# A change to a kernel

A Trainium2 kernel in raw Bass. Each change is traced through the code before it is run; then its result is given, and at the end why.

## The inputs

From the reference program:

~~~python
kernel_name = 'mk_audio_tower_d1_tok_audfeat512_r4_4b8731'
~~~

The reference program's inputs, by name, type and shape:

~~~text
x: float32 [32, 375, 128]
L0_tok_W: float32 [128, 128]
L0_tok_b: float32 [128]
L0_attn_Wu: float32 [384, 128]
L0_attn_bu: float32 [384]
L0_attn_Wv: float32 [384, 128]
L0_attn_bv: float32 [384]
L0_attn_Wo: float32 [128, 384]
L0_attn_bo: float32 [128]
L0_attn_Wp: float32 [128, 1]
L0_attn_bp: float32 [128]
L0_attn_Wl: float32 [3, 128, 128]
L0_attn_bl: float32 [3, 128]
L0_attn_Wr: float32 [384, 128]
L0_attn_br: float32 [384]
L0_ffn_Wg: float32 [128, 8]
L0_ffn_bg: float32 [8]
L0_ffn_W1: float32 [8, 128, 512]
L0_ffn_b1: float32 [8, 512]
L0_ffn_W2: float32 [8, 512, 128]
L0_ffn_b2: float32 [8, 128]
~~~

## The kernel

This version passes the check below. Parts that the changes do not touch are left out, as marked.

~~~python
from contextlib import ExitStack
import concourse.bass as bass
from concourse import mybir
F32 = mybir.dt.float32
F32R = mybir.dt.float32r
I32 = mybir.dt.int32
U32 = mybir.dt.uint32
ALU = mybir.AluOpType
ACT = mybir.ActivationFunctionType
P = 128
B, L, D = 32, 375, 128
K = 128
LO = L - K + 1
HALF = LO // 2
NB = 2
TOK = NB * LO
T = B // NB
PAIRS = T // 2
CH = 384
MC = CH // P
NE, FF = 8, 512
FC = FF // P
# ... lines 23 to 29 stand in the diff
def build(nc, x, feat, mats, cols, rows, b1, w1, w2, out):
    h_dram = nc.dram_tensor("h_dram", [T, P, TOK], F32).ap()
    xn_dram = nc.dram_tensor("xn_dram", [T, P, 2, TOK], F32).ap()
    u_dram = nc.dram_tensor("u_dram", [T, P, MC, TOK], F32).ap()
    lag_dram = nc.dram_tensor("lag_dram", [CH, LAGS], F32).ap()
    o_dram = nc.dram_tensor("o_dram", [CH, B, LO], F32).ap()
    comb_dram = nc.dram_tensor("comb_dram", [2, NE * GROUPS, HALF], F32).ap()
    with ExitStack() as ctx:
        def sem(name):
            return ctx.enter_context(nc.semaphore(name))
        def in_sbuf(stack):
            return lambda name, shape, dt=F32: stack.enter_context(nc.sbuf_tensor(name, shape, dt))
        bank = [ctx.enter_context(nc.psum_tensor(f"bank{i}", [P, 512], F32)) for i in range(8)]
        sb = in_sbuf(ctx)
# ... lines 44 to 46 left out
        centre = sb("centre", [P, P])
        mean_mat = sb("mean_mat", [P, P])
        ident = sb("ident", [P, P])
        row_mean = sb("row_mean", [1, P])
        eps_col = sb("eps_col", [P, 1])
# ... lines 52 to 75 stand in the diff
        ee = [fb(f"ee{s}", [P, NB, LO - 1]) for s in range(2)]
        sc = [fb(f"sc{s}", [P, NB, L]) for s in range(2)]
        ht = [fb(f"ht{s}", [P, TOK]) for s in range(2)]
        sq1 = [fb(f"sq1{s}", [P, TOK]) for s in range(2)]
        lnv1 = [fb(f"lnv1{s}", [P, TOK]) for s in range(2)]
        y01 = [fb(f"y01{s}", [P, TOK]) for s in range(2)]
        ys1 = [fb(f"ys1{s}", [P, TOK]) for s in range(2)]
        nt1 = [fb(f"nt1{s}", [P, TOK]) for s in range(2)]
        xn1 = [fb(f"xn1{s}", [P, TOK]) for s in range(2)]
        hl1 = [fb(f"hl1{s}", [P, 2, TOK], F32R) for s in range(2)]
        first.close()
        second = ExitStack()
# ... lines 88 to 105 stand in the diff
        h2 = [sb(f"h2{s}", [P, TOK]) for s in range(2)]
        sq2 = sb("sq2", [P, TOK])
        lnv2 = sb("lnv2", [P, TOK])
        y02 = sb("y02", [P, TOK])
        ys2 = sb("ys2", [P, TOK])
        nt2 = sb("nt2", [P, TOK])
        xn2 = sb("xn2", [P, TOK])
        hl3 = [sb(f"hl3{s}", [P, 2, TOK], F32R) for s in range(2)]
# ... lines 114 to 118 left out
        gap = sb("gap", [HALF, GROUPS])
        ed = sb("ed", [HALF, GROUPS])
        es = sb("es", [HALF, GROUPS])
        pr = sb("pr", [HALF, 2, GROUPS])
        oh = sb("oh", [HALF, 2, GROUPS, NE])
# ... lines 124 to 129 stand in the diff
        scaled = [sb(f"scaled{r}", [P, TOK]) for r in range(2)]
        acc = [sb(f"acc{s}", [P, TOK]) for s in range(2)]
        mats_in, cols_in, feat_in = sem("mats_in"), sem("cols_in"), sem("feat_in")
        consts = sem("consts")
        iota_done = sem("iota_done")
        z_done, tau_done, coef_steps = sem("z_done"), sem("tau_done"), sem("coef_steps")
        fold_mm, fold_hi, fold_lo = sem("fold_mm"), sem("fold_hi"), sem("fold_lo")
        lag_h, lag_sq, lag_ms, lag_rms = sem("lag_h"), sem("lag_sq"), sem("lag_ms"), sem("lag_rms")
        lag_add, lag_inv, lag_g, lag_mm = sem("lag_add"), sem("lag_inv"), sem("lag_g"), sem("lag_mm")
        lag_out, lag_stored = sem("lag_out"), sem("lag_stored")
        x_in = [sem(f"x_in{s}") for s in range(2)]
        conv_steps, conv_done = sem("conv_steps"), sem("conv_done")
        h_done, xc_done, sq_done, var_done = sem("h_done"), sem("xc_done"), sem("sq_done"), sem("var_done")
        ln_done, y0_done, ys_done = sem("ln_done"), sem("y0_done"), sem("ys_done")
        nt_done, w_done, xn_done = sem("nt_done"), sem("w_done"), sem("xn_done")
        hi_done, lo_done = sem("hi_done"), sem("lo_done")
        stored1 = [sem(f"stored1{s}") for s in range(2)]
        xn_in = [sem(f"xn_in{s}") for s in range(2)]
        uv_mm, uv_act = sem("uv_mm"), sem("uv_act")
# ... lines 149 to 158 stand in the diff
        nt2_done, w2s, xn2_done, hi2, lo2 = (sem(n) for n in ("nt2_done", "w2s", "xn2_done", "hi2", "lo2"))
        gate_mm, gate_steps, gap_exp, comb_done, combT, cT_done = (
            sem(n) for n in ("gate_mm", "gate_steps", "gap_exp", "comb_done", "combT", "cT_done"))
        comb_stored = [sem(f"comb_stored{s}") for s in range(2)]
        cb_in = [sem(f"cb_in{s}") for s in range(2)]
# ... lines 164 to 170 stand in the diff
            return col_sb[:, c:c + 1]
        block = ctx.enter_context(nc.Block())
        @block.sync
        def _(sp):
# ... lines 175 to 181 stand in the diff
            sp.dma_start(featT[:], feat).then_inc(feat_in, 16)
            for s in range(2):
                sp.dma_start(xt[s][:], x[:, NB * s:NB * s + NB, :]).then_inc(x_in[s], 16)
            sp.wait_ge(lag_out, MC)
            sp.dma_start(lag_dram.rearrange("(m p) n -> p m n", p=P), lag_sb[:]).then_inc(lag_stored, 16)
            def tokens(i, more):
                for s in range(2):
                    t = 2 * i + s
                    if more:
                        sp.wait_ge(conv_done, 2 * t + 2)
                        sp.dma_start(xt[s][:], x[:, bass.ds(NB * (t + 2), NB), :]).then_inc(x_in[s], 16)
                for s in range(2):
                    t = 2 * i + s
                    sp.wait_ge(h_done, H_CR + 2 * t + 2)
                    sp.dma_start(h_dram[bass.ds(t, 1)].rearrange("a p n -> (a p) n"), ht[s][:]).then_inc(stored1[s], 16)
                    sp.wait_ge(hi_done, t + 1)
                    sp.wait_ge(lo_done, t + 1)
                    sp.dma_start(xn_dram[bass.ds(t, 1)].rearrange("a p k n -> (a p) k n"), hl1[s][:].bitcast(F32)).then_inc(stored1[s], 16)
# ... lines 200 to 202 left out
            for s in range(2):
                sp.wait_ge(stored1[s], ST_CR + 32 * PAIRS)
            for s in range(2):
                sp.dma_start(hl2[s][:].bitcast(F32), xn_dram[s]).then_inc(xn_in[s], 16)
            def project(i, more):
                for s in range(2):
                    t = 2 * i + s
                    sp.wait_ge(uv_act, UV_CR + 7 * t + 3)
                    sp.dma_start(u_dram[bass.ds(t, 1)].rearrange("a p m n -> (a p) m n"), ut[s][:]).then_inc(u_stored[s], 16)
                    if more:
                        sp.wait_ge(uv_mm, 7 * t + 7)
                        sp.dma_start(hl2[s][:].bitcast(F32), xn_dram[bass.ds(t + 2, 1)].rearrange("a p k n -> (a p) k n")
                                     ).then_inc(xn_in[s], 16)
            with sp.Fori(0, PAIRS - 1) as i:
                project(i, True)
# ... lines 218 to 255 stand in the diff
                    sp.dma_start(oo[s][:, c].rearrange("p (b l) -> p b l", b=NB),
                                 o_dram[P * c:P * c + P, bass.ds(NB * t, NB), :]).then_inc(uoh_in[s], 16)
                sp.dma_start(hh[s][:], h_dram[bass.ds(t, 1)].rearrange("a p n -> (a p) n")).then_inc(uoh_in[s], 16)
            def spread_comb(t, s, i):
                if not (isinstance(t, int) and t < 2):
# ... lines 261 to 263 left out
                sp.wait_ge(comb_stored[s], 16 * i + 16)
                flat = bass.AP(comb_dram.tensor, comb_dram.offset + s * NE * TOK, [[0, P], [1, NE * TOK]])
# ... lines 266 to 271 stand in the diff
                    t = 2 * i + s
                    if load:
# ... lines 274 to 285 left out
            for s in range(2):
                sp.wait_ge(out_stored[s], 16 * PAIRS)
        @block.gpsimd
        def _(pool):
            pool.memset(mean_mat[:], 1.0 / D).then_inc(consts, 1)
            pool.memset(row_mean[:], 1.0 / D).then_inc(consts, 1)
            pool.memset(centre[:], -1.0 / D).then_inc(consts, 1)
            pool.memset(ident[:], 0.0).then_inc(consts, 1)
            pool.wait_ge(consts, 4)
            pool.affine_select(out=centre[:], in_=centre[:], compare_op=ALU.not_equal, fill=1.0 - 1.0 / D,
                               base=0, pattern=[[-1, P]], channel_multiplier=1).then_inc(consts, 1)
            pool.affine_select(out=ident[:], in_=ident[:], compare_op=ALU.not_equal, fill=1.0,
                               base=0, pattern=[[-1, P]], channel_multiplier=1).then_inc(consts, 1)
            pool.iota(idx_i[:], pattern=[[-1, LAGS]], base=LO - 1, channel_multiplier=0).then_inc(iota_done, 1)
# ... lines 300 to 318 stand in the diff
                        if not first:
                            pool.wait_ge(out_stored[s], 16 * i)
                        src = h2[s]
                    else:
# ... lines 323 to 336 stand in the diff
                pe.matmul(ps, w_hi_, a_hi, start=start, stop=False)
                pe.matmul(ps, w_hi_, a_lo, start=False, stop=False)
                return pe.matmul(ps, w_lo_, a_hi, start=False, stop=stop)
            pe.wait_ge(mats_in, 16)
            pe.wait_ge(feat_in, 16)
            pe.matmul(bank[0][:, 0:B], m(M_TOK, P), featT[:], start=True, stop=True).then_inc(z_done, 1)
# ... lines 343 to 349 left out
            for layer in range(4):
                pe.wait_ge(lag_sq, layer + 1)
                pe.matmul(bank[3][:, 0:LAGS], mean_mat[:], r_sq[:], start=True, stop=True).then_inc(lag_ms, 1)
# ... lines 353 to 376 left out
            pe.wait_ge(xn_done, XN_CR + T)
            pe.wait_ge(lag_out, MC)
            def project(i):
                for s in range(2):
# ... lines 381 to 383 left out
                    for c in range(MC):
                        pe.wait_ge(uv_act, 7 * t + c + 1)
                        split_product(bank[c][:, 0:TOK], uvg_hi[:, P * c:P * c + P], uvg_lo[:, P * c:P * c + P],
                                      hi, lo, True, True).then_inc(uv_mm, 1)
                    for q in range(GROUPS):
# ... lines 389 to 391 left out
                        pe.matmul(ps, th, uvg_hi[:, CH:2 * CH], start=True, stop=False)
                        pe.matmul(ps, th, uvg_lo[:, CH:2 * CH], start=False, stop=False)
                        pe.matmul(ps, tl, uvg_hi[:, CH:2 * CH], start=False, stop=True).then_inc(uv_mm, 1)
            with pe.Fori(0, PAIRS) as i:
# ... lines 396 to 427 stand in the diff
                    pe.wait_ge(cT_done, t)
                for c in range(MC):
                    mm = pe.matmul(ATT[:, 0:TOK], m(M_O + P * c, P), uu[s][:, c], start=c == 0, stop=c == MC - 1)
                mm.then_inc(att_done, 1)
            def prep_xc(t, s):
                pe.wait_ge(h2_done, t + 1)
                if not (isinstance(t, int) and t < 1):
                    pe.wait_ge(xn2_done, t)
# ... lines 436 to 442 stand in the diff
                gh, gl = uvg_hi[:, 2 * CH:UVG], uvg_lo[:, 2 * CH:UVG]
                for q in range(GROUPS):
                    th = hl3[s][:, 0, HALF * q:HALF * q + HALF]
                    tl = hl3[s][:, 1, HALF * q:HALF * q + HALF]
# ... lines 447 to 450 left out
                mm.then_inc(gate_mm, 1)
            def prep_turn(t):
# ... lines 453 to 459 stand in the diff
                if f == 0 and not (isinstance(t, int) and t == 0 and e < 2):
                    pe.wait_ge(scaled_done, NE * t + e - 1)
                w = slice(P * f, P * f + P)
# ... lines 463 to 508 stand in the diff
            act.activation(coef[:, 0], bank[0][:, 0:B], ACT.Sigmoid, bias=tok_bias[:], scale=0.1).then_inc(tau_done, 1)
            HU = UVG // 2
            for k in range(2):
                act.wait_ge(fold_mm, k + 1)
                act.activation(uvg_hi[:, k * HU:(k + 1) * HU], bank[1 + k][:, 0:HU], ACT.Copy).then_inc(fold_hi, 1)
            act.wait_ge(iota_done, 3)
            act.activation(r_h[:], idx_f[:], ACT.Identity, bias=col(C_BP), scale=col(C_WP)).then_inc(lag_h, 1)
            for layer in range(4):
                act.wait_ge(lag_h, layer + 1)
                act.activation(r_sq[:], r_h[:], ACT.Square).then_inc(lag_sq, 1)
                act.wait_ge(lag_ms, layer + 1)
                act.activation(r_rms[:], bank[3][:, 0:LAGS], ACT.Sqrt).then_inc(lag_rms, 1)
                if layer < 3:
                    act.wait_ge(lag_mm, layer + 1)
                    act.activation(r_h[:], bank[4][:, 0:LAGS], ACT.Identity, bias=col(C_BL + layer)).then_inc(lag_h, 1)
# ... lines 524 to 528 left out
            def norm1(i):
                for s in range(2):
                    t = 2 * i + s
                    act.wait_ge(conv_done, 2 * t + 2)
                    act.wait_ge(stored1[s], 32 * i + ST_CR)
                    for b in range(NB):
                        act.activation(ht[s][:, LO * b:LO * b + LO], sc[s][:, b, K - 1:L], ACT.Copy,
                                       scale=tn[s][:, 2, b:b + 1]).then_inc(h_done, 1)
# ... lines 537 to 540 left out
                for s in range(2):
# ... lines 542 to 544 left out
                    act.activation(lnv1[s][:], bank[2 + s][:, 0:TOK], ACT.Ln, bias=eps_col[:]).then_inc(ln_done, 1)
                    act.wait_ge(ln_done, t + 1)
                    act.activation(y01[s][:], lnv1[s][:], ACT.Exp, scale=-0.5).then_inc(y0_done, 1)
                    act.wait_ge(y0_done, t + 1)
                    act.activation(ys1[s][:], y01[s][:], ACT.Square).then_inc(ys_done, 1)
                for s in range(2):
                    t = 2 * i + s
                    act.wait_ge(xn_done, XN_CR + t + 1)
                    act.activation(hl1[s][:, 0], xn1[s][:], ACT.Copy, bias=1.0).then_inc(hi_done, 1)
            with act.Fori(0, PAIRS) as i:
                norm1(i)
            def project(i):
                for s in range(2):
                    t = 2 * i + s
                    act.wait_ge(u_stored[s], 16 * i + DMA_CR)
                    for c in range(MC):
                        act.wait_ge(uv_mm, 7 * t + c + 1)
                        act.activation(ut[s][:, c], bank[c][:, 0:TOK], ACT.Silu).then_inc(uv_act, 1)
                    for q in range(GROUPS):
                        act.wait_ge(uv_mm, 7 * t + 4 + q)
                        act.activation(V[:, q % 2, :, bass.ds(NB * t + q // 2, 1)].rearrange("p c a -> p (c a)"),
                                       bank[3 + q][0:HALF, 0:CH], ACT.Silu).then_inc(uv_act, 1)
# ... lines 567 to 592 stand in the diff
                act.activation(y02[:], lnv2[:], ACT.Exp, scale=-0.5).then_inc(y0s, 1)
                act.wait_ge(y0s, t + 1)
                act.activation(ys2[:], y02[:], ACT.Square).then_inc(yss, 1)
            def prep_hi(t, s):
                act.wait_ge(xn2_done, t + 1)
                if not (isinstance(t, int) and t < 2):
                    act.wait_ge(up_mm, NE * FC * (t - 1))
                act.activation(hl3[s][:, 0], xn2[:], ACT.Copy, bias=1.0).then_inc(hi2, 1)
            def prep_exp(t):
                act.wait_ge(gate_steps, 2 * t + 2)
                act.activation(ed[:], gap[:], ACT.Exp).then_inc(gap_exp, 1)
# ... lines 604 to 614 stand in the diff
                    j = NE * FC * t + k
# ... lines 616 to 622 stand in the diff
            prep_exp(0)
            tile(0, 0, True)
            tile(1, 1, True)
            with act.Fori(1, PAIRS - 1) as i:
                for s in range(2):
                    tile(2 * i + s, s, True)
            tile(T - 2, 0, True)
            tile(T - 1, 1, False)
# ... lines 631 to 637 stand in the diff
            dve.wait_ge(iota_done, 2)
            dve.tensor_copy(idx_f[:], idx_i[:]).then_inc(iota_done, 1)
            dve.tensor_copy(iota_e[0:P], iota_i[:])
            n = 1
            def step(ins):
                nonlocal n
                n += 1
                ins.then_inc(coef_steps, 1)
# ... lines 646 to 656 left out
            for k in range(2):
                dve.wait_ge(fold_hi, k + 1)
                dve.tensor_tensor(uvg_lo[:, k * HU:(k + 1) * HU], bank[1 + k][:, 0:HU],
                                  uvg_hi[:, k * HU:(k + 1) * HU].bitcast(F32), ALU.subtract).then_inc(fold_lo, 1)
            for layer in range(4):
                dve.wait_ge(lag_rms, layer + 1)
                dve.tensor_scalar(r_rms[:], r_rms[:], 1e-8, None, ALU.add).then_inc(lag_add, 1)
# ... lines 664 to 667 left out
            def conv(i):
                for s in range(2):
# ... lines 670 to 673 left out
                    for b in range(NB):
# ... lines 675 to 678 left out
                        dve.tensor_tensor_scan(sc[s][:, b, 0:K], tn[s][:, 0, b:b + 1].to_broadcast([P, K]),
                                               xt[s][:, b, 0:K], 0.0, ALU.mult, ALU.add).then_inc(conv_steps, 1)
# ... lines 681 to 685 left out
            def norm1(i):
# ... lines 687 to 697 left out
                for s in range(2):
                    t = 2 * i + s
                    dve.wait_ge(hi_done, t + 1)
                    dve.scalar_tensor_tensor(hl1[s][:, 1], xn1[s][:], 1.0, hl1[s][:, 0].bitcast(F32),
                                             ALU.add, ALU.subtract).then_inc(lo_done, 1)
            conv(0)
            with dve.Fori(1, PAIRS) as i:
                conv(i)
# ... lines 706 to 725 stand in the diff
                if not (isinstance(t, int) and t < 2):
# ... lines 727 to 737 stand in the diff
                dve.scalar_tensor_tensor(xn2[:], XC[:, 0:TOK], -0.5, nt2[:], ALU.mult, ALU.mult).then_inc(xn2_done, 1)
            def prep_lo(t, s):
                dve.wait_ge(hi2, t + 1)
                dve.scalar_tensor_tensor(hl3[s][:, 1], xn2[:], 1.0, hl3[s][:, 0].bitcast(F32), ALU.add, ALU.subtract
                                         ).then_inc(lo2, 1)
            G_A = 2
            route_steps, top_steps = sem("route_steps"), sem("top_steps")
            def prep_top(t):
                dve.wait_ge(gate_mm, t + 1)
                dve.tensor_copy(lg[:], ATT[0:HALF, 0:NE * GROUPS].rearrange("p (g e) -> p g e", e=NE)
                                ).then_inc(gate_steps, 1)
                dve.wait_ge(gate_steps, G_A * t + 1)
# ... lines 750 to 755 stand in the diff
                    dve.max_index(topi[:, g], top[:, g], lg[:, g]).then_inc(top_steps, 1)
                dve.tensor_tensor(gap[:], top[:, :, 1], top[:, :, 0], ALU.subtract).then_inc(gate_steps, 1)
            def prep_comb(t):
# ... lines 759 to 764 left out
                dve.tensor_scalar(es[:], ed[:], 1.0, None, ALU.add).then_inc(route_steps, 1)
# ... lines 766 to 768 left out
                dve.tensor_tensor(pr[:, 1], ed[:], pr[:, 0], ALU.mult).then_inc(route_steps, 1)
                for j in range(2):
                    dve.tensor_tensor(oh[:, j], iota_e[0:HALF], bc(topf[:, :, j]), ALU.is_equal).then_inc(route_steps, 1)
                dve.wait_ge(route_steps, S * t + 6)
                for j in range(2):
                    dve.tensor_tensor(oh[:, j], oh[:, j], bc(pr[:, j]), ALU.mult).then_inc(route_steps, 1)
# ... lines 775 to 777 left out
                dve.tensor_tensor(comb[:].rearrange("p e g -> p g e"), oh[:, 0], oh[:, 1], ALU.add).then_inc(comb_done, 1)
            def prep_turn(t):
                dve.wait_ge(combT, t + 1)
                dve.tensor_copy(cT[:], ATT[0:NE * GROUPS, 64:64 + HALF]).then_inc(cT_done, 1)
            def scale(t, e, s, i):
                dve.wait_ge(down_mm, NE * FC * t + FC * e + FC)
# ... lines 784 to 830 stand in the diff
    from concourse.bass_utils import run_bass_kernel_spmd as run
    a = {k: np.asarray(v) for k, v in inputs.items()}
# ... lines 833 to 857 left out
~~~

## The check

Each version is built for the chip and then run in the instruction-level simulator with its race detector on. The run must end, and the outputs must be finite and agree with the reference within bounds. A version can fail by a data race, a semaphore race, a deadlock, NaN or inf, wrong values, a read of memory that it has not written, or a refusal by the build. The simulator fills memory that was never written with NaN and refuses most reads of bytes that still belong to an earlier tile.

## Change 1, to the kernel above

~~~diff
--- before.py
+++ after.py
@@ -23,7 +23,11 @@
 GROUPS = TOK // HALF
 LN_EPS = 1e-5
 SKEW = LO + HALF
-LAGS = 2 * LO
+LAGS = 512
+Q = 64
+QG = 4
+GR = CH // QG
+IT, GI = NE, GR // NE
 M_TOK, M_L0, M_R, M_UVG, M_O, M_END = 0, 128, 512, 896, 1672, 2056
 UVG = 2 * CH + NE
 C_TOKB, C_WP, C_BP, C_BL, C_BR, C_BO, C_B2, C_END = 0, 1, 2, 3, 6, 9, 10, 18
@@ -52,24 +56,29 @@
         iota_e = sb("iota_e", [P, GROUPS, NE])
         uvg_hi = sb("uvg_hi", [P, UVG], F32R)
         uvg_lo = sb("uvg_lo", [P, UVG], F32R)
+        lag_stack = ExitStack()
+        lb = in_sbuf(lag_stack)
+        idx_i = lb("idx_i", [P, LAGS], I32)
+        idx_f = lb("idx_f", [P, LAGS])
+        r_h = lb("r_h", [P, LAGS])
+        r_sq = lb("r_sq", [P, LAGS])
+        r_rms = lb("r_rms", [P, LAGS])
+        r_inv = lb("r_inv", [P, LAGS])
+        r_g = lb("r_g", [P, LAGS])
+        lag_sb = lb("lag_sb", [P, MC, LAGS])
+        featT = lb("featT", [P, B])
+        coef = lb("coef", [P, 3, B])
+        pw = lb("pw", [P, 8, B])
+        den = lb("den", [P, 7, B])
+        tok_bias = lb("tok_bias", [P, 1])
+        lag_stack.close()
+        w1_hi = sb("w1_hi", [P, NE, FF], F32R)
+        w1_lo = sb("w1_lo", [P, NE, FF], F32R)
         early = ExitStack()
         eb = in_sbuf(early)
         V = eb("V", [HALF, 2, CH, B])
-        featT = eb("featT", [P, B])
-        coef = eb("coef", [P, 3, B])
-        pw = eb("pw", [P, 8, B])
-        den = eb("den", [P, 7, B])
-        tok_bias = eb("tok_bias", [P, 1])
         first = ExitStack()
         fb = in_sbuf(first)
-        idx_i = fb("idx_i", [P, LAGS], I32)
-        idx_f = fb("idx_f", [P, LAGS])
-        r_h = fb("r_h", [P, LAGS])
-        r_sq = fb("r_sq", [P, LAGS])
-        r_rms = fb("r_rms", [P, LAGS])
-        r_inv = fb("r_inv", [P, LAGS])
-        r_g = fb("r_g", [P, LAGS])
-        lag_sb = fb("lag_sb", [P, MC, LAGS])
         iota_i = fb("iota_i", [P, GROUPS, NE], I32)
         xt = [fb(f"xt{s}", [P, NB, L]) for s in range(2)]
         tn = [fb(f"tn{s}", [P, 3, NB]) for s in range(2)]
@@ -88,18 +97,19 @@
         gb = in_sbuf(second)
         hl2 = [gb(f"hl2{s}", [P, 2, TOK], F32R) for s in range(2)]
         ut = [gb(f"ut{s}", [P, MC, TOK]) for s in range(2)]
+        second.close()
+        third = ExitStack()
+        hb = in_sbuf(third)
         TR = 4
-        skew = [gb(f"skew{r}", [HALF, 4, SKEW]) for r in range(TR)]
-        ot = [gb(f"ot{s}", [P, 4, LO]) for s in range(2)]
-        vst = [gb(f"vst{s}", [HALF, 2, 16, B]) for s in range(2)]
-        second.close()
+        skew = [hb(f"skew{r}", [P, QG, Q + Q + SKEW]) for r in range(TR)]
+        ot = [hb(f"ot{q}", [P, 4, LO]) for q in range(3)]
+        vst = [hb(f"vst{q}", [HALF, 2, 16, B]) for q in range(3)]
+        w1_raw = hb("w1_raw", [P, FF])
+        b1_raw = hb("b1_raw", [1, FF])
+        third.close()
         early.close()
-        w1_hi = sb("w1_hi", [P, NE, FF], F32R)
-        w1_lo = sb("w1_lo", [P, NE, FF], F32R)
         w2_hi = sb("w2_hi", [P, NE, FF], F32R)
         w2_lo = sb("w2_lo", [P, NE, FF], F32R)
-        wst = [sb(f"wst{s}", [P, FF]) for s in range(4)]
-        bst = [sb(f"bst{s}", [1, FF]) for s in range(2)]
         uu = [sb(f"uu{s}", [P, MC, TOK]) for s in range(2)]
         oo = [sb(f"oo{s}", [P, MC, TOK]) for s in range(2)]
         hh = [sb(f"hh{s}", [P, TOK]) for s in range(2)]
@@ -124,6 +134,9 @@
         comb = sb("comb", [HALF, NE, GROUPS])
         cT = sb("cT", [NE * GROUPS, HALF])
         cb = [sb(f"cb{s}", [P, NE, TOK]) for s in range(2)]
+        staging = ExitStack()
+        w2_raw = [in_sbuf(staging)(f"w2_raw{k}", [P, FF]) for k in range(2)]
+        staging.close()
         NR = 4
         hid_hi = [sb(f"hid_hi{r}", [P, TOK], F32R) for r in range(NR)]
         hid_lo = [sb(f"hid_lo{r}", [P, TOK], F32R) for r in range(NR)]
@@ -149,10 +162,11 @@
         u_stored = [sem(f"u_stored{s}") for s in range(2)]
         skew_in = [sem(f"skew_in{r}") for r in range(TR)]
         v_staged = sem("v_staged")
-        toep_mm, toep_a, toep_v = sem("toep_mm"), sem("toep_a"), sem("toep_v")
-        o_stored = [sem(f"o_stored{s}") for s in range(2)]
-        wst_in = [sem(f"wst_in{s}") for s in range(4)]
-        w1_mm, w_hi, w_lo = sem("w1_mm"), sem("w_hi"), sem("w_lo")
+        toep_mm, toep_out, skew_ready = sem("toep_mm"), sem("toep_out"), sem("skew_ready")
+        o_stored = [sem(f"o_stored{q}") for q in range(3)]
+        w1_in, w1_mm, w1_hi_done, w1_lo_done = (sem(n) for n in ("w1_in", "w1_mm", "w1_hi_done", "w1_lo_done"))
+        w2_in = [sem(f"w2_in{k}") for k in range(2)]
+        w2_hi_done, w2_lo_done = sem("w2_hi_done"), sem("w2_lo_done")
         uoh_in = [sem(f"uoh_in{s}") for s in range(2)]
         y_done, att_done, h2_done = sem("y_done"), sem("att_done"), sem("h2_done")
         xc2, sq2_done, var2, ln2, y0s, yss = (sem(n) for n in ("xc2", "sq2_done", "var2", "ln2", "y0s", "yss"))
@@ -164,7 +178,7 @@
         up_mm, hid_h, hid_l, down_mm = sem("up_mm"), sem("hid_h"), sem("hid_l"), sem("down_mm")
         scaled_done, added = sem("scaled_done"), sem("added")
         out_stored = [sem(f"out_stored{s}") for s in range(2)]
-        H_CR, XN_CR, UV_CR, EV_CR, ST_CR, DMA_CR = 4, 2, 7, 2, 32, 16
+        H_CR, XN_CR, UV_CR, EV_CR, W_CR, ST_CR, DMA_CR = 4, 2, 7, 4, 1, 32, 16
         def m(a, n):
             return mat_sb[:, a:a + n]
         def col(c):
@@ -175,7 +189,8 @@
             for s in range(2):
                 sp.sem_inc(stored1[s], ST_CR)
                 sp.sem_inc(u_stored[s], DMA_CR)
-                sp.sem_inc(o_stored[s], DMA_CR)
+            for q in range(3):
+                sp.sem_inc(o_stored[q], DMA_CR)
             sp.dma_start(mat_sb[:], mats).then_inc(mats_in, 16)
             sp.dma_start(col_sb[:], cols).then_inc(cols_in, 16)
             sp.dma_start(row_sb[:], rows).then_inc(cols_in, 16)
@@ -218,38 +233,40 @@
             project(PAIRS - 1, False)
             sp.wait_ge(lag_stored, 16)
             def load_skew(g, r):
-                c0 = 4 * g
-                src = bass.AP(lag_dram.tensor, lag_dram.offset + c0 * LAGS, [[1, HALF], [LAGS, 4], [1, SKEW]])
-                sp.dma_start(skew[r][:], src).then_inc(skew_in[r], 16)
-            o_groups = o_dram.rearrange("(n q c) b l -> n (c b) q l", q=4, c=4)
+                width = SKEW + Q
+                dst = skew[r][0:Q, :, Q:Q + width] if r % 2 == 0 else skew[r][Q:P, :, 0:width]
+                src = bass.AP(lag_dram.tensor, lag_dram.offset + QG * g * LAGS, [[1, Q], [LAGS, QG], [1, width]])
+                sp.dma_start(dst, src).then_inc(skew_in[r], 16)
+            def load_w1(e):
+                sp.dma_start(w1_raw[:], w1[:, bass.ds(e, 1)].rearrange("p a n -> p (a n)")).then_inc(w1_in, 16)
+                sp.dma_start(b1_raw[:], b1[bass.ds(e, 1), :]).then_inc(w1_in, 16)
+            o_groups = o_dram.rearrange("(n q c) b l -> n (c b) q l", q=4, c=QG)
+            for s in range(2):
+                sp.wait_ge(u_stored[s], DMA_CR + 16 * PAIRS)
+            sp.wait_ge(uv_mm, 7 * T)
             for r in range(TR):
                 load_skew(r, r)
+            load_w1(0)
             def toeplitz(i, more):
-                for k in range(2):
+                for q in range(3):
                     for r in range(TR):
-                        if more or k == 0:
-                            g = 8 * i + 4 * k + r
+                        if more or q < 2:
+                            g = GI * i + 4 * q + r
                             sp.wait_ge(toep_mm, g + 1)
                             load_skew(g + TR, r)
-                    sp.wait_ge(toep_a, 4 * i + 2 * k + 2 + EV_CR)
-                    sp.wait_ge(toep_v, 4 * i + 2 * k + 2 + EV_CR)
-                    sp.dma_start(o_groups[bass.ds(2 * i + k, 1)].rearrange("a p q l -> (a p) q l"), ot[k][:]
-                                 ).then_inc(o_stored[k], 16)
-            with sp.Fori(0, 11) as i:
+                    sp.wait_ge(toep_out, EV_CR + GI * i + 4 * q + 4)
+                    sp.dma_start(o_groups[bass.ds(3 * i + q, 1)].rearrange("a p q l -> (a p) q l"), ot[q][:]
+                                 ).then_inc(o_stored[q], 16)
+                if more:
+                    sp.wait_ge(w1_mm, i + 1)
+                    load_w1(i + 1)
+            with sp.Fori(0, IT - 1) as i:
                 toeplitz(i, True)
-            toeplitz(11, False)
+            toeplitz(IT - 1, False)
             for k in range(2):
-                sp.wait_ge(o_stored[k], DMA_CR + 16 * 12)
-            for s in range(2):
-                sp.wait_ge(u_stored[s], DMA_CR + 16 * PAIRS)
-            for e in range(NE):
-                for k, w in enumerate((w1, w2)):
-                    s = 2 * (e % 2) + k
-                    if e >= 2:
-                        sp.wait_ge(w_lo, 2 * (e - 2) + k + 1)
-                    sp.dma_start(wst[s][:], w[:, e]).then_inc(wst_in[s], 16)
-                    if k == 0:
-                        sp.dma_start(bst[e % 2][:], b1[e:e + 1, :]).then_inc(wst_in[s], 16)
+                sp.dma_start(w2_raw[k][:], w2[:, k]).then_inc(w2_in[k], 16)
+            for q in range(3):
+                sp.wait_ge(o_stored[q], DMA_CR + 16 * IT)
             def load_uoh(t, s):
                 sp.dma_start(uu[s][:], u_dram[bass.ds(t, 1)].rearrange("a p m n -> (a p) m n")).then_inc(uoh_in[s], 16)
                 for c in range(MC):
@@ -266,6 +283,9 @@
                 sp.dma_start(cb[s][:].rearrange("p e n -> p (e n)"), flat).then_inc(cb_in[s], 16)
             load_uoh(0, 0)
             load_uoh(1, 1)
+            for e in range(2, NE):
+                sp.wait_ge(w2_lo_done, e - 1)
+                sp.dma_start(w2_raw[e % 2][:], w2[:, e]).then_inc(w2_in[e % 2], 16)
             spread_comb(0, 0, 0)
             def tiles(i, prep_last, load):
                 for s in range(2):
@@ -300,19 +320,17 @@
             pool.iota(iota_i[:], pattern=[[0, GROUPS], [1, NE]], base=0, channel_multiplier=0).then_inc(iota_done, 1)
             pool.wait_ge(uv_act, UV_CR + 7 * T)
             def stage_v(i, first):
-                for k in range(2):
+                for q in range(3):
                     if not first:
-                        pool.wait_ge(toep_mm, 8 * i + 4 * k - 4)
-                    pool.tensor_copy(vst[k][:], V[:, :, bass.ds(32 * i + 16 * k, 16), :]).then_inc(v_staged, 1)
+                        pool.wait_ge(toep_mm, GI * i + 4 * q + 4 - GI)
+                    pool.tensor_copy(vst[q][:], V[:, :, bass.ds(48 * i + 16 * q, 16), :]).then_inc(v_staged, 1)
             stage_v(0, True)
-            with pool.Fori(1, 12) as i:
+            with pool.Fori(1, IT) as i:
                 stage_v(i, False)
             def gated(t, s, i):
                 pool.wait_ge(uoh_in[s], 80 * (i + 1))
                 pool.tensor_tensor(uu[s][:], uu[s][:], oo[s][:], ALU.mult).then_inc(y_done, 1)
-            def experts(t, s, i, prep, first):
-                if prep:
-                    gated(t + 1, 1 - s, i if s == 0 else i + 1)
+            def experts(t, s, i, more, first):
                 for e in range(NE):
                     pool.wait_ge(scaled_done, NE * t + e + 1)
                     if e == 0:
@@ -323,14 +341,17 @@
                         pool.wait_ge(added, NE * t + e)
                         src = acc[s]
                     pool.tensor_tensor(acc[s][:], src[:], scaled[e % 2][:], ALU.add).then_inc(added, 1)
+                    if e == 4 and more:
+                        gated(t + 2, s, i + 1)
             gated(0, 0, 0)
+            gated(1, 1, 0)
             for s in range(2):
                 experts(s, s, 0, True, True)
             with pool.Fori(1, PAIRS - 1) as i:
                 for s in range(2):
                     experts(2 * i + s, s, i, True, False)
             for s in range(2):
-                experts(T - 2 + s, s, PAIRS - 1, s == 0, False)
+                experts(T - 2 + s, s, PAIRS - 1, False, False)
         @block.tensor
         def _(pe):
             def split_product(ps, w_hi_, w_lo_, a_hi, a_lo, start, stop):
@@ -396,32 +417,29 @@
                 project(i)
             pe.wait_ge(uv_act, UV_CR + 7 * T)
             def toeplitz(i):
-                for r in range(8):
-                    pe.wait_ge(skew_in[r % TR], 32 * i + 16 * (r // TR) + 16)
-                    pe.wait_ge(toep_a if r % 2 == 0 else toep_v, 4 * i + r // 2 + 1)
+                for r in range(GI):
+                    if r == GI // 2:
+                        pe.wait_ge(w1_in, 32 * i + 32)
+                        pe.wait_ge(w1_lo_done, i + W_CR)
+                        pe.matmul(bank[4][:], centre[:], w1_raw[:], start=True, stop=False)
+                        pe.matmul(bank[4][:], row_mean[:], b1_raw[:], start=False, stop=True).then_inc(w1_mm, 1)
+                    pe.wait_ge(skew_ready, GI * i + r + 1)
+                    pe.wait_ge(toep_out, GI * i + r + 1)
+                    if r % 4 == 0:
+                        pe.wait_ge(v_staged, 3 * i + r // 4 + 1)
                     ps = bank[r % 4]
-                    if r % 4 == 0:
-                        pe.wait_ge(v_staged, 2 * i + r // 4 + 1)
                     for k in range(2):
-                        for c in range(4):
+                        for c in range(QG):
                             mm = pe.matmul(ps[32 * c:32 * c + 32, 0:LO],
-                                           vst[r // 4][:, k, 4 * (r % 4) + c, :],
-                                           skew[r % TR][:, c, HALF * k:HALF * k + LO],
+                                           vst[r // 4][:, k, QG * (r % 4) + c, :],
+                                           skew[r % TR][0:HALF, c, Q + HALF * k:Q + HALF * k + LO],
                                            start=k == 0, stop=k == 1, skip_group_check=True)
                     mm.then_inc(toep_mm, 1)
-            with pe.Fori(0, 12) as i:
+            with pe.Fori(0, IT) as i:
                 toeplitz(i)
-            pe.wait_ge(toep_a, EV_CR + 48)
-            pe.wait_ge(toep_v, EV_CR + 48)
-            for e in range(NE):
-                pe.wait_ge(wst_in[2 * (e % 2)], 32 * (e // 2) + 32)
-                if e >= 2:
-                    pe.wait_ge(w_lo, 2 * e - 3)
-                pe.matmul(bank[e % 2][:], centre[:], wst[2 * (e % 2)][:], start=True, stop=False)
-                pe.matmul(bank[e % 2][:], row_mean[:], bst[e % 2][:],
-                          start=False, stop=True).then_inc(w1_mm, 1)
-            pe.wait_ge(w_lo, 2 * NE)
-            UP, DOWN, ATT, XC, VAR = (bank[0], bank[1], bank[2]), (bank[3], bank[4]), bank[5], bank[6], bank[7]
+            pe.wait_ge(toep_out, EV_CR + GR)
+            pe.wait_ge(w1_lo_done, W_CR + NE)
+            UP, DOWN, ATT, XC = bank[0:4], bank[4:6], bank[6], bank[7]
             def prep_att(t, s):
                 pe.wait_ge(y_done, t + 1)
                 if not (isinstance(t, int) and t < 1):
@@ -436,7 +454,7 @@
                 pe.matmul(XC[:, 0:TOK], centre[:], h2[s][:], start=True, stop=True).then_inc(xc2, 1)
             def prep_var(t):
                 pe.wait_ge(sq2_done, t + 1)
-                pe.matmul(VAR[:, 0:TOK], mean_mat[:], sq2[:], start=True, stop=True).then_inc(var2, 1)
+                pe.matmul(ATT[:, 0:TOK], mean_mat[:], sq2[:], start=True, stop=True).then_inc(var2, 1)
             def prep_gate(t, s):
                 pe.wait_ge(hi2, t + 1)
                 pe.wait_ge(lo2, t + 1)
@@ -453,7 +471,7 @@
                 pe.wait_ge(comb_done, t + 1)
                 pe.transpose(ATT[0:NE * GROUPS, 64:64 + HALF], comb[:].rearrange("p e g -> p (e g)"),
                              ident[0:HALF, 0:HALF]).then_inc(combT, 1)
-            def down(t, k, s):
+            def down(t, k):
                 e, f = k // FC, k % FC
                 j = NE * FC * t + k
                 pe.wait_ge(hid_l, j + 1)
@@ -463,46 +481,51 @@
                 mm = split_product(DOWN[e % 2][:, 0:TOK], w2_hi[:, e, w], w2_lo[:, e, w],
                                    hid_hi[k % NR][:], hid_lo[k % NR][:], f == 0, f == FC - 1)
                 mm.then_inc(down_mm, 1)
-            LAG = 2
-            def tile(t, s, prep):
-                for k in range(NE * FC + LAG):
+            def up(t, k, s):
+                e, f = k // FC, k % FC
+                if not (isinstance(t, int) and t == 0 and k < 4):
+                    pe.wait_ge(hid_l, NE * FC * t + k - 3)
+                split_product(UP[k % 4][:, 0:TOK], w1_hi[:, e, P * f:P * f + P], w1_lo[:, e, P * f:P * f + P],
+                              hl3[s][:, 0], hl3[s][:, 1], True, True).then_inc(up_mm, 1)
+            LAG = 3
+            def tile(t, s, prep=True, first=False):
+                for k in range(NE * FC):
                     if prep:
-                        if k == 4:
+                        if k == 1:
                             prep_att(t + 1, 1 - s)
-                        if k == 7:
+                        if k == 5:
                             prep_xc(t + 1, 1 - s)
-                        if k == 10:
+                        if k == 8:
                             prep_var(t + 1)
                         if k == 19:
                             prep_gate(t + 1, 1 - s)
-                        if k == 25:
+                        if k == 26:
                             prep_turn(t + 1)
-                    if k < NE * FC:
-                        e, f = k // FC, k % FC
-                        j = NE * FC * t + k
-                        if not (isinstance(t, int) and t == 0 and k < 3):
-                            pe.wait_ge(hid_l, j - 1 if k < 2 else j - 2)
-                        split_product(UP[k % 3][:, 0:TOK], w1_hi[:, e, P * f:P * f + P], w1_lo[:, e, P * f:P * f + P],
-                                      hl3[s][:, 0], hl3[s][:, 1], True, True).then_inc(up_mm, 1)
+                    up(t, k, s)
                     if k >= LAG:
-                        down(t, k - LAG, s)
+                        down(t, k - LAG)
+                    elif not first:
+                        down(t - 1, NE * FC + k - LAG)
             prep_att(0, 0)
             prep_xc(0, 0)
             prep_var(0)
             prep_gate(0, 0)
             prep_turn(0)
-            tile(0, 0, True)
-            tile(1, 1, True)
+            pe.wait_ge(w2_lo_done, NE)
+            tile(0, 0, first=True)
+            tile(1, 1)
             with pe.Fori(1, PAIRS - 1) as i:
                 for s in range(2):
-                    tile(2 * i + s, s, True)
-            tile(T - 2, 0, True)
-            tile(T - 1, 1, False)
+                    tile(2 * i + s, s)
+            tile(T - 2, 0)
+            tile(T - 1, 1, prep=False)
+            for k in range(NE * FC - LAG, NE * FC):
+                down(T - 1, k)
         @block.scalar
         def _(act):
             act.sem_inc(h_done, H_CR)
             act.sem_inc(uv_act, UV_CR)
-            act.sem_inc(toep_a, EV_CR)
+            act.sem_inc(toep_out, EV_CR)
             act.wait_ge(cols_in, 32)
             act.wait_ge(z_done, 1)
             act.wait_ge(coef_steps, 1)
@@ -567,26 +590,27 @@
             with act.Fori(0, PAIRS) as i:
                 project(i)
             def toeplitz(i):
-                for r in range(0, 8, 2):
+                for r in range(GI):
                     if r % 4 == 0:
                         act.wait_ge(o_stored[r // 4], 16 * i + DMA_CR)
-                    act.wait_ge(toep_mm, 8 * i + r + 1)
-                    act.activation(ot[r // 4][:, r % 4, ::-1], bank[r % 4][:, 0:LO], ACT.Copy).then_inc(toep_a, 1)
-            with act.Fori(0, 12) as i:
+                    act.wait_ge(toep_mm, GI * i + r + 1)
+                    act.activation(ot[r // 4][:, r % 4, ::-1], bank[r % 4][:, 0:LO], ACT.Copy).then_inc(toep_out, 1)
+                    if r == GI // 2:
+                        act.wait_ge(w1_mm, i + 1)
+                        act.activation(w1_hi[:, bass.ds(i, 1)].rearrange("p a n -> p (a n)"), bank[4][:], ACT.Copy
+                                       ).then_inc(w1_hi_done, 1)
+            with act.Fori(0, IT) as i:
                 toeplitz(i)
             for e in range(NE):
-                act.wait_ge(w1_mm, e + 1)
-                act.activation(w1_hi[:, e], bank[e % 2][:], ACT.Copy).then_inc(w_hi, 1)
-                s = 2 * (e % 2) + 1
-                act.wait_ge(wst_in[s], 16 * (e // 2) + 16)
-                act.activation(w2_hi[:, e], wst[s][:], ACT.Copy).then_inc(w_hi, 1)
-            ATT, XC, VAR = bank[5], bank[6], bank[7]
+                act.wait_ge(w2_in[e % 2], 16 * (e // 2) + 16)
+                act.activation(w2_hi[:, e], w2_raw[e % 2][:], ACT.Copy).then_inc(w2_hi_done, 1)
+            ATT, XC = bank[6], bank[7]
             def prep_sq(t):
                 act.wait_ge(xc2, t + 1)
                 act.activation(sq2[:], XC[:, 0:TOK], ACT.Square).then_inc(sq2_done, 1)
             def prep_rstd(t):
                 act.wait_ge(var2, t + 1)
-                act.activation(lnv2[:], VAR[:, 0:TOK], ACT.Ln, bias=eps_col[:]).then_inc(ln2, 1)
+                act.activation(lnv2[:], ATT[:, 0:TOK], ACT.Ln, bias=eps_col[:]).then_inc(ln2, 1)
                 act.wait_ge(ln2, t + 1)
                 if not (isinstance(t, int) and t < 1):
                     act.wait_ge(xn2_done, t)
@@ -604,11 +628,11 @@
             def tile(t, s, prep):
                 for k in range(NE * FC):
                     if prep:
+                        if k == 6:
+                            prep_sq(t + 1)
                         if k == 9:
-                            prep_sq(t + 1)
-                        if k == 12:
                             prep_rstd(t + 1)
-                        if k == 17:
+                        if k == 16:
                             prep_hi(t + 1, 1 - s)
                         if k == 23:
                             prep_exp(t + 1)
@@ -616,7 +640,7 @@
                     act.wait_ge(up_mm, j + 1)
                     if not (isinstance(t, int) and t == 0 and k < NR):
                         act.wait_ge(down_mm, j - NR + 1)
-                    act.activation(hid_hi[k % NR][:], bank[k % 3][:, 0:TOK], ACT.Relu).then_inc(hid_h, 1)
+                    act.activation(hid_hi[k % NR][:], bank[k % 4][:, 0:TOK], ACT.Relu).then_inc(hid_h, 1)
             prep_sq(0)
             prep_rstd(0)
             prep_hi(0, 0)
@@ -631,7 +655,7 @@
         @block.vector
         def _(dve):
             dve.sem_inc(xn_done, XN_CR)
-            dve.sem_inc(toep_v, EV_CR)
+            dve.sem_inc(w1_lo_done, W_CR)
             dve.memset(eps_col[:], LN_EPS)
             dve.wait_ge(cols_in, 32)
             dve.tensor_scalar(tok_bias[:], col(C_TOKB), 0.1, -3.0, ALU.mult, ALU.add).then_inc(coef_steps, 1)
@@ -706,20 +730,27 @@
                 norm1(i - 1)
             norm1(PAIRS - 1)
             def toeplitz(i):
-                for r in range(1, 8, 2):
-                    if r % 4 == 1:
-                        dve.wait_ge(o_stored[r // 4], 16 * i + DMA_CR)
-                    dve.wait_ge(toep_mm, 8 * i + r + 1)
-                    dve.tensor_copy(ot[r // 4][:, r % 4, ::-1], bank[r % 4][:, 0:LO]).then_inc(toep_v, 1)
-            with dve.Fori(0, 12) as i:
+                for r in range(GI):
+                    b = skew[r % TR]
+                    dve.wait_ge(skew_in[r % TR], 16 * (3 * i + r // TR) + 16)
+                    if r % 2 == 0:
+                        ins = dve.tensor_copy(b[Q:P, :, Q:Q + SKEW], b[0:Q, :, 2 * Q:2 * Q + SKEW])
+                    else:
+                        ins = dve.tensor_copy(b[0:Q, :, Q:Q + SKEW], b[Q:P, :, 0:SKEW])
+                    ins.then_inc(skew_ready, 1)
+                    if r == GI // 2 + 2:
+                        dve.wait_ge(w1_hi_done, i + 1)
+                        w = bass.ds(i, 1)
+                        dve.tensor_tensor(w1_lo[:, w].rearrange("p a n -> p (a n)"), bank[4][:],
+                                          w1_hi[:, w].rearrange("p a n -> p (a n)").bitcast(F32), ALU.subtract
+                                          ).then_inc(w1_lo_done, 1)
+            with dve.Fori(0, IT) as i:
                 toeplitz(i)
-            for e in range(NE):
-                dve.wait_ge(w_hi, 2 * e + 1)
-                dve.tensor_tensor(w1_lo[:, e], bank[e % 2][:], w1_hi[:, e].bitcast(F32), ALU.subtract).then_inc(w_lo, 1)
-                dve.wait_ge(w_hi, 2 * e + 2)
-                dve.tensor_tensor(w2_lo[:, e], wst[2 * (e % 2) + 1][:], w2_hi[:, e].bitcast(F32), ALU.subtract
-                                  ).then_inc(w_lo, 1)
-            ATT, XC, VAR = bank[5], bank[6], bank[7]
+            def split_w2(e):
+                dve.wait_ge(w2_hi_done, e + 1)
+                dve.tensor_tensor(w2_lo[:, e], w2_raw[e % 2][:], w2_hi[:, e].bitcast(F32), ALU.subtract
+                                  ).then_inc(w2_lo_done, 1)
+            ATT, XC = bank[6], bank[7]
             def prep_h2(t, s, i):
                 dve.wait_ge(att_done, t + 1)
                 dve.wait_ge(uoh_in[s], 80 * (i + 1))
@@ -727,11 +758,13 @@
                     dve.wait_ge(added, NE * (t - 2) + 1)
                 dve.scalar_tensor_tensor(h2[s][:], ATT[:, 0:TOK], col(C_BO), hh[s][:], ALU.add, ALU.add
                                          ).then_inc(h2_done, 1)
-            def prep_xn(t):
+            def prep_nt(t):
                 dve.wait_ge(yss, t + 1)
-                dve.scalar_tensor_tensor(nt2[:], VAR[:, 0:TOK], LN_EPS, ys2[:], ALU.add, ALU.mult).then_inc(nt2_done, 1)
+                dve.scalar_tensor_tensor(nt2[:], ATT[:, 0:TOK], LN_EPS, ys2[:], ALU.add, ALU.mult).then_inc(nt2_done, 1)
+            def prep_w(t):
                 dve.wait_ge(nt2_done, t + 1)
                 dve.scalar_tensor_tensor(nt2[:], nt2[:], -3.0, y02[:], ALU.add, ALU.mult).then_inc(w2s, 1)
+            def prep_xn(t):
                 dve.wait_ge(w2s, t + 1)
                 if not (isinstance(t, int) and t < 1):
                     dve.wait_ge(lo2, t)
@@ -750,6 +783,7 @@
                 dve.memset(turn[:], 0.0)
                 for g in range(GROUPS):
                     dve.max(top[:, g], lg[:, g]).then_inc(top_steps, 1)
+            def prep_index(t):
                 dve.wait_ge(top_steps, 8 * t + GROUPS)
                 dve.memset(turn[:], 0.0)
                 for g in range(GROUPS):
@@ -784,47 +818,65 @@
                 dve.wait_ge(cb_in[s], 16 * i + 16)
                 if not (isinstance(t, int) and t == 0 and e < 2):
                     dve.wait_ge(added, NE * t + e - 1)
-                dve.scalar_tensor_tensor(scaled[e % 2][:], bank[3 + e % 2][:, 0:TOK], col(C_B2 + e), cb[s][:, e],
+                dve.scalar_tensor_tensor(scaled[e % 2][:], bank[4 + e % 2][:, 0:TOK], col(C_B2 + e), cb[s][:, e],
                                          ALU.add, ALU.mult).then_inc(scaled_done, 1)
-            def tile(t, s, i, prep):
-                for k in range(NE * FC + 4):
+            def tile(t, s, i, prep=True, first=False):
+                for k in range(NE * FC):
                     if prep:
-                        if k == 6:
+                        if k == 3:
                             prep_h2(t + 1, 1 - s, i if s == 0 else i + 1)
+                        if k == 12:
+                            prep_nt(t + 1)
+                        if k == 13:
+                            prep_w(t + 1)
                         if k == 14:
                             prep_xn(t + 1)
                         if k == 17:
                             prep_lo(t + 1, 1 - s)
+                        if k == 20:
+                            prep_top(t + 1)
                         if k == 21:
-                            prep_top(t + 1)
+                            prep_index(t + 1)
                         if k == 24:
                             prep_comb(t + 1)
                         if k == 28:
                             dve.wait_ge(comb_stored[s], 16 * i + 16)
                             prep_turn(t + 1)
-                    if k < NE * FC:
-                        j = NE * FC * t + k
-                        dve.wait_ge(hid_h, j + 1)
-                        if not (isinstance(t, int) and t == 0 and k < NR):
-                            dve.wait_ge(down_mm, j - NR + 1)
-                        dve.scalar_tensor_tensor(hid_lo[k % NR][:], bank[k % 3][:, 0:TOK], 0.0,
-                                                 hid_hi[k % NR][:].bitcast(F32), ALU.max, ALU.subtract
-                                                 ).then_inc(hid_l, 1)
-                    if k >= 4 and k % FC == 3 and k // FC >= 1:
-                        scale(t, k // FC - 1, s, i)
+                    j = NE * FC * t + k
+                    dve.wait_ge(hid_h, j + 1)
+                    if not (isinstance(t, int) and t == 0 and k < NR):
+                        dve.wait_ge(down_mm, j - NR + 1)
+                    dve.scalar_tensor_tensor(hid_lo[k % NR][:], bank[k % 4][:, 0:TOK], 0.0,
+                                             hid_hi[k % NR][:].bitcast(F32), ALU.max, ALU.subtract
+                                             ).then_inc(hid_l, 1)
+                    if k % FC == 3:
+                        if k > 4:
+                            scale(t, k // FC - 1, s, i)
+                        elif not first:
+                            scale(t - 1, NE - 1, 1 - s, i if s == 1 else i - 1)
+            for e in range(3):
+                split_w2(e)
             prep_h2(0, 0, 0)
+            for e in range(3, 6):
+                split_w2(e)
+            prep_nt(0)
+            prep_w(0)
             prep_xn(0)
+            split_w2(6)
             prep_lo(0, 0)
+            split_w2(7)
             prep_top(0)
+            prep_index(0)
             prep_comb(0)
             prep_turn(0)
-            tile(0, 0, 0, True)
-            tile(1, 1, 0, True)
+            tile(0, 0, 0, first=True)
+            tile(1, 1, 0)
             with dve.Fori(1, PAIRS - 1) as i:
                 for s in range(2):
-                    tile(2 * i + s, s, i, True)
-            tile(T - 2, 0, PAIRS - 1, True)
-            tile(T - 1, 1, PAIRS - 1, False)
+                    tile(2 * i + s, s, i)
+            tile(T - 2, 0, PAIRS - 1)
+            tile(T - 1, 1, PAIRS - 1, prep=False)
+            scale(T - 1, NE - 1, 1, PAIRS - 1)
 def kernel(**inputs):
     import numpy as np
     import concourse.bacc as bacc
~~~

### Trace

1. Hunks in order.
   - Constants: LAGS 496→512, Q=64, QG=4, GR=96, IT=8, GI=12.
   - SBUF: lag and coefficient tensors sit under w1_hi/w1_lo; a `third` stack holds skew, ot×3, vst×3, w1_raw and b1_raw; w2_raw sits under hid_hi.
   - Semaphores: toep_out, skew_ready, w1_*, w2_*, EV_CR=4, W_CR=1.
   - SP: half-height skew loads, W1 streamed inside the Toeplitz loop, W2 afterwards.
   - Pool: three vst stages, `gated` two tiles ahead.
   - PE: W1 centring on bank 4, four UP banks 0–3, DOWN on 4–5, ATT also used for variance, LAG 3 across tiles.
   - ACT: evacuates every Toeplitz group.
   - DVE: fills the missing skew half, splits weights, and its prep steps move.

2. Skew contents. LO=248, HALF=124, SKEW=372, width=436. Even r: partition p<64, column 64+n holds lag[p+n]. The copy `b[Q:P, :, Q:Q + SKEW]` from `b[0:Q, :, 2 * Q:...]` puts lag[p+64+n] on partition 64+p. Odd r: partition 64+p, column n holds lag[p+n], so column 64+n is already lag[64+p+n], and the copy gives the lower half lag[p+n]. PE reads columns 64 to 64+124+248=436, all written. The largest lag index is 63+435=498, below 512; 512 fp32 is exactly one PSUM bank.

3. Skew slots. Is a slot overwritten while in use? `load_skew(g + TR, r)` waits toep_mm g+1, and that matmul waited on skew_ready, which follows the DVE copy. Loads number 4+7·12+8=96. Slot r waits 16·(3i+r//4)+16: first 16, last 384, 24 loads. 12 is a multiple of 4, so slot parity is stable. One load per slot is in flight, so its semaphore cannot be filled by another.

4. Toeplitz banks. PE waits toep_out ≥ g+1 with credit 4, so group g-4 is evacuated: g=0 wants 1 and has 4; g=95 wants 96, meaning 92 evacuations. The last SP wait is 4+84+12=100, equal to EV_CR+GR. The ot stores wait 4+12i+4q+4. Pool waits 12i+4q-8: i=1, q=0 gives 4, the prior readers of vst[0].

5. W1 path. PE at r=6 waits w1_in 32i+32 (both loads) and w1_lo_done i+1; the credit covers i=0. ACT copies bank 4 after w1_mm, DVE subtracts after w1_hi_done, and PE's next write waits for DVE. These orders keep the three engines apart on bank 4, as the Trainium skill's PSUM page demands per bank and quadrant. Could DVE stall at r=8? It has published skew 8, and the W1 chain depends only on groups up to 6, so it moves. The subtract has one PSUM and one SBUF input, which is legal.

6. Aliases. The lag tensors total about 23 KB, under w1's 32768. The first w1_hi write follows w1_in, whose load follows lag_stored, the u stores and all of uv_mm; coefficient readers finished before stored1. Skew covers hl2 and ut: SP waits u_stored for both slots and uv_mm 112. vst and ot lie over `first` tensors; Pool and ACT reach them through uv_act, which stands behind xn_in and stored1. iota_i's reader on DVE is the early copy, ahead of the DVE work of `conv` and `norm1` that feeds stored1.

7. W2 staging. By the visible sizes w2_raw falls near byte 118000 from V's base, inside skew (98304–130304) and before ot. Its loads follow toep_out=100, so matmuls and copies are over. w2_hi/w2_lo over V: Pool's last staging precedes that count. hid_hi over w2_raw: PE waits `w2_lo_done, NE` before the first up product. hid_lo, scaled and acc over ot: SP drains every o_stored before load_uoh, which feeds y_done and everything after.

8. Start-up cycle? SP holds load e until w2_lo_done ≥ e-1. ACT copies all eight before prep_sq(0), and DVE stops in prep_nt(0) for yss. Load 7 needs 6 splits; DVE does splits 0–5 before prep_nt(0). Split 3 comes after prep_h2(0), needing only uoh_in and att_done, both independent of ACT. Splits 6 and 7 then use copies already made. It closes.

9. Space. Early peak: 32768 + 98304 + skew 32000 + ot 11904 + vst 12288 + 4096 = 191360. Known base: mats 8224, cols 72, uvg 6208, four 512-byte rows 2048, iota_e 128, eps 4 = 16684, giving 208044. The limit is about 208 KiB, leaving about 4,800 for row_sb and padding. row_sb's line is left out; a UVG-long row is 3104. No overflow follows from the printed lines.

10. Expert pipeline. up(j) waits hid_l ≥ j-3, so product j-4 in that bank has been read by ACT and DVE. hid j waits down_mm j-3; PE issued down(j-4) before up(j). At t=1, k=0..2 run downs 29–31 of tile 0. down(t,0) waits scaled_done 8t-1, supplied by scale(t-1,6) at DVE k=31. scale(t-1,7) at k=3 needs down 31, issued at PE k=2. Its pair index is i for s=1 and i-1 for s=0, correct; the closing call and the final three downs finish tile 15.

11. Shared ATT. att(t+1) is read by h2; XC waits h2_done, square follows, and variance waits sq2_done, so overwriting is ordered. Ln reads before yss, then nt2 reads; gate waits lo2, which follows. Transpose waits comb_done; next att waits cT_done. Cross-engine order by k: PE 1, DVE 3, PE 5, ACT 6, PE 8, ACT 9, DVE 12–14, ACT 16, DVE 17, PE 19, DVE 20–21, ACT 23, DVE 24, PE 26, DVE 28. Each consumer lies at a later k than its producer, within what the hidden rings allow.

12. Pool's early `gated(t + 2, s, i + 1)` waits 80(i+2). Could it block? After e=4, scale(t,6) needs added 8t+5, already given, so DVE passes k=31. SP's exact waits before the reload are left out; the reload for t+2 belongs to turn t and needs only tile t's prep, already past. Calls total 16, and prep_h2(t+1) gets its gate from turn t-1.

13. Nothing found fails. The riskiest new access is the skew half-copy, closed by skew_in before it and `pe.wait_ge(skew_ready, GI * i + r + 1)` after it. Remaining doubt lies in the tight SBUF total and the unseen SP lines. The forecast is a pass.

Verdict before the run: it passes the check (chance of passing: 77 in 100).

### Result

The version passed the check.

## Why change 1 passed

A near version failed with a data race:

~~~text
RaceCondition: Single-core race (core 0)
WRITE(skew0) without proper synchronization with prior op READ(hl21) which is PE instruction #373, but this WRITE is only synchronized with PE instructions through #371. The current op is SDMA packets on HWDGE queue of SP (qSPDynamicHW) engines 0,1,2,3,4,5,6,7,8,9,10,11,12,13,14,15 (#85 on engine 0).
Prior Instruction I-1005 :  PE Matmult out=[dt.float32@bank3_set:[[512, 124], [1, 384]]] in=[dt.float32r@uvg_lo_set+384:[[776, 128], [1, 384]], dt.float32r@hl21_set:[[992, 128], [1, 124]]] start_tensor_calc=False stop_tensor_calc=False tile_size=(128, 128) tile_position=(0, 0) 
[cut]
~~~

From that version to this one:

~~~diff
--- before.py
+++ after.py
@@ -244,4 +244,5 @@
             for s in range(2):
                 sp.wait_ge(u_stored[s], DMA_CR + 16 * PAIRS)
+            sp.wait_ge(uv_mm, 7 * T)
             for r in range(TR):
                 load_skew(r, r)
~~~

The version holds because SP drains every reader of `hl2` before it reuses those bytes. The change moves `skew` from the stack that holds `hl2` and `ut` to `third`, opened after `second.close()`. By the printed shapes, `skew0` takes the first 8000 bytes from the base that the two stacks share and the two `hl2` slots take the first 7936, so the first skew loads write over both.

The `u_stored` waits do not cover those readers. `project` stores `ut` after `uv_act` reaches `UV_CR + 7 * t + 3`, so only three of a tile's seven product groups are sure to be finished. For t = 15 that is 7 + 105 + 3 = 115, or 108 groups. The four V groups may still be reading `hl21`.

The near version lacks only `sp.wait_ge(uv_mm, 7 * T)`, and its message names exactly this pair: WRITE(skew0) against READ(hl21) in PE #373, a bank3 product with `uvg_lo` offset 384, the first V group. #371 is likely the last matmul of the third `ut` product. The added wait asks for 7 × 16 = 112, all groups. The deciding rule, that a reuse of bytes must be ordered after their last reader, comes from the message; the counts come from the code. The pass does not settle chip behaviour (not run).

The trace in hindsight. The forecast was right. Step 6 decided it: it says that skew covers `hl2` and `ut` and that SP waits for `u_stored` in both slots and for `uv_mm` 112. It does not say why `u_stored` alone is too weak, and step 13 ranks the skew half-copy as riskier than this reuse. 

Step 9 rested on the left-out `row_sb` line and a guessed 3104 bytes; the build shows that the kernel fits. Step 12 rested on left-out SP waits; the run ended, so in the simulator there is no deadlock there. Step 7 placed `w2_raw` approximately, across left-out tensors; the race detector found no conflict. Step 6's claim on coefficient readers also leaned on left-out lines.

To carry over. When a buffer moves from beside another tensor to on top of it, list all readers of the old tensor and check that the wait counts the last one; a wait on a store made midway through a tile's products leaves the later products unordered.
